# A change to a kernel

A Trainium2 kernel in raw Bass. Each change is traced through the code before it is run; then its result is given, and at the end why.

## The inputs

From the reference program:

~~~python
kernel_name = 'mk_macaron_d1_jaxref_r8_ab15b7'
~~~

The reference program's inputs, by name, type and shape:

~~~text
L0_attn_x: float32 [32, 256, 128]
L0_attn_Wqkv: float32 [384, 128]
L0_attn_bqkv: float32 [384]
L0_attn_Wout: float32 [128, 128]
L0_attn_bout: float32 [128]
L0_attn_proj: float32 [16, 8, 64]
L0_ffn_W1: float32 [128, 512]
L0_ffn_b1: float32 [512]
L0_ffn_W2: float32 [512, 128]
L0_ffn_b2: float32 [128]
L0_ffn_ln_gamma: float32 [128]
L0_ffn_ln_beta: float32 [128]
L0_ffn_Wr: float32 [128, 8]
L0_ffn_br: float32 [8]
~~~

## The kernel

This version passes the check below. Parts that the changes do not touch are left out, as marked.

~~~python
import math
from contextlib import ExitStack
import concourse.bass as bass
from concourse import mybir
F32 = mybir.dt.float32
F16 = mybir.dt.float16
F32R = mybir.dt.float32r
I32 = mybir.dt.int32
ALU = mybir.AluOpType
ACT = mybir.ActivationFunctionType
AX_X = mybir.AxisListType.X
P = 128
# ... lines 13 to 16 left out
class Steps:
    def __init__(self, eng, sem, before):
        self.eng, self.sem, self.before, self.n = eng, sem, before, 0
    def __call__(self, ins):
        self.n += 1
        ins.then_inc(self.sem, 1)
        self.eng.wait_ge(self.sem, self.before + self.n)
def macaron_kernel(nc, x_in, Wqkv, bqkv, Wout, bout, proj, W1, b1, W2, b2, gamma, beta, Wr, br, out):
    B, S, C = x_in.shape
    H, D, M = proj.shape
    FF = W1.shape[1]
    E = Wr.shape[1]
    G = B * S // P
    SUB = 4
    T = SUB * P
    NT = G // SUB
    NSEQ = T // S
    FC = FF // P
# ... lines 35 to 37 left out
    HG = 4
    GROUPS = H // HG
# ... lines 40 to 42 left out
    COPIES = P // (HG * D)
    VW = 32
# ... lines 45 to 48 left out
    with ExitStack() as ctx:
        def sb(name, shape, dt=F32):
            return ctx.enter_context(nc.sbuf_tensor(name, shape, dt))
        def bank(name):
            return ctx.enter_context(nc.psum_tensor(name, [P, 512], F32))
        def sem(name):
            return ctx.enter_context(nc.semaphore(name))
        x = sb("x_all", [P, G, C])
        ident = sb("ident", [P, P])
        causal = sb("causal", [P, AW])
        w1 = [sb("w1_clean", [P, FC, P]), sb("w1_perturbed", [P, FC, P])]
        w2 = [sb("w2_clean", [P, FC, P]), sb("w2_perturbed", [P, FC, P])]
        b1c = [sb("b1_clean", [P, FC]), sb("b1_perturbed", [P, FC])]
        b2c = [sb("b2_clean", [P, 1]), sb("b2_perturbed", [P, 1])]
# ... lines 63 to 78 left out
        w1h = [sb("w1h_clean", [P, FC, P], F32R), sb("w1h_perturbed", [P, FC, P], F32R)]
        w1l = [sb("w1l_clean", [P, FC, P], F32R), sb("w1l_perturbed", [P, FC, P], F32R)]
        wr_g = sb("wr_g", [P, VW])
        beta_wide = sb("beta_wide", [P, P])
        wr_l = sb("wr_l", [P, E])
        logit_b = sb("logit_b", [P, E])
        BITS = 31
        mag = [sb("abs_w1", [P, FF]), sb("abs_w2", [P, FF])]
        ab1 = sb("abs_b1", [P, FC])
        ab2 = sb("abs_b2", [P, 1])
        ab1_row = sb("abs_b1_row", [P, FF])
        ab2_row = sb("abs_b2_row", [P, C])
# ... lines 91 to 97 stand in the diff
        keep = [sb(f"keep{g}", [P, 2], I32) for g in range(2)]
        cnt = [sb(f"cnt{g}", [P, 2], F16) for g in range(2)]
        bits = sb("bits", [P, BITS], I32)
        bits_f = sb("bits_f", [P, BITS])
        n_less = sb("n_less", [P, FC + 1])
        n_more = sb("n_more", [P, FC + 1])
        bn6 = sb("bn6", [P, SUB, 6])
        mv = sb("mean_var", [P, SUB, 2])
        minus_half = sb("minus_half", [P, SUB])
# ... lines 107 to 110 left out
        rstd = sb("rstd", [P, SUB])
        ratio = sb("ratio", [P, SUB])
        rstd2 = sb("rstd2", [P, SUB])
        xn = sb("xn", [P, SUB, C])
# ... lines 115 to 120 stand in the diff
        zmax = sb("zmax", [P, SUB])
        ez = sb("ez", [P, SUB, E])
        esum = sb("esum", [P, SUB])
        etot = sb("etot", [P, SUB])
        erec = sb("erec", [P, SUB])
# ... lines 126 to 136 stand in the diff
        rden = sb("rden", [P, SUB, HG])
        ctxn = sb("ctxn", [P, SUB, C])
        ctxnT = sb("ctxnT", [P, T])
# ... lines 140 to 146 stand in the diff
        L_BANK = bk[6]
        Q_BANK, KEY_BANK = bk[0], bk[1]
        S_BANK = [bk[2], bk[3], bk[4]]
        C_BANK = bk[5]
# ... lines 151 to 156 left out
        x_loaded = sem("x_loaded")
# ... lines 158 to 163 left out
        search_step = sem("search_step")
        mask_ready = sem("mask_ready")
        cnt_psum = sem("cnt_psum")
        cnt_ready = sem("cnt_ready")
        tot_ready = sem("tot_ready")
        b_loaded = sem("b_loaded")
# ... lines 170 to 173 left out
        weights_ready = sem("weights_ready")
# ... lines 175 to 179 left out
        xnT_psum = sem("xnT_psum")
        xnT_ready = sem("xnT_ready")
        xnTh_step = sem("xnTh_step")
        xnT_split = sem("xnT_split")
# ... lines 184 to 188 left out
        b_ready = sem("b_ready")
        ratio_step = sem("ratio_step")
        rstd2_ready = sem("rstd2_ready")
        logT_psum = sem("logT_psum")
        logT_ready = sem("logT_ready")
# ... lines 194 to 199 stand in the diff
        hid_ready = sem("hid_ready")
        hid_used = sem("hid_used")
        y_ready = sem("y_ready")
        ytok_psum = sem("ytok_psum")
        y_added = sem("y_added")
# ... lines 205 to 225 left out
        N_W, N_COLS, N_B, N_X = 3, 7 + COPIES * HG, FC + 3, 5
# ... lines 227 to 229 left out
        def _(sp):
# ... lines 231 to 255 left out
            with sp.Fori(0, NT) as i:
                sp.wait_ge(y_added, 2 * (i + NT) + 3)
                sp.dma_start(out_dram[:, bass.ds(i * SUB, SUB), :], x[:, bass.ds(i * SUB, SUB), :]).then_inc(stored, 16)
            sp.wait_ge(stored, 16 * NT)
        @block.scalar
        def _(act):
            column = lambda v: v.rearrange("(f a) -> f a", a=1)
            row = lambda v, n: v.rearrange("(a c) -> a c", a=1).to_broadcast([P, n])
            for c in range(FC):
                act.dma_start(b1c[0][:, c:c + 1], column(b1[c * P:(c + 1) * P])).then_inc(b_loaded, 16)
            act.dma_start(b2c[0][:, :], column(b2)).then_inc(b_loaded, 16)
            act.dma_start(ab1_row[:, :], row(b1, FF)).then_inc(b_loaded, 16)
            act.dma_start(ab2_row[:, :], row(b2, C)).then_inc(b_loaded, 16)
            for a in range(2):
                act.dma_start(bqk_sb[:, a:a + 1], column(bqkv[a * C:(a + 1) * C])).then_inc(cols_loaded, 16)
            act.dma_start(gamma_sb[:, :], column(gamma)).then_inc(cols_loaded, 16)
            act.dma_start(beta_sb[:, :], column(beta)).then_inc(cols_loaded, 16)
            act.dma_start(bv_rows[:, :], row(bqkv[2 * C:3 * C], C)).then_inc(cols_loaded, 16)
            act.dma_start(bout_rows[:, :], row(bout, C)).then_inc(cols_loaded, 16)
            act.dma_start(br_rows[:, :], row(br, E)).then_inc(cols_loaded, 16)
            def xnT_copy(n):
                act.wait_ge(xnT_psum, n + 1)
                nc.scalar.copy(xnT[:, :], X_BANK[:, :]).then_inc(xnT_ready, 1)
# ... lines 279 to 286 stand in the diff
                    if k >= 4:
                        act.wait_ge(hid_used, K2 * t + k - 3)
                    nc.scalar.activation(hid[k % 4][:, :], H_BANK[k % 3][:, :], ACT.Gelu_apprx_tanh,
                                         bias=b1c[e][:, c:c + 1]).then_inc(hid_ready, 1)
                    if k == 1:
                        act.wait_ge(logT_psum, t + 1)
                        nc.scalar.copy(logT[:, :], L_BANK[:, 0:P]).then_inc(logT_ready, 1)
                    if k == 5:
                        act.wait_ge(hid_used, K2 * t + FC)
                        nc.scalar.activation(yT[0][:, :], Y_BANK[0][:, :], ACT.Identity,
                                             bias=b2c[0][:, 0:1]).then_inc(y_ready, 1)
# ... lines 298 to 303 stand in the diff
                    if p >= 2 and a == 0:
                        act.wait_ge(score_psum, COMBOS * i + 4 * (p - 1))
                    nc.scalar.activation(dst[p % 2][:, :], src[:, :], ACT.Relu).then_inc(feat_ready, 1)
            def qk_high(i, a):
# ... lines 308 to 311 left out
                nc.scalar.activation(qk_part[0][:, a, :], X_BANK[:, :], ACT.Identity,
                                     bias=bqk_sb[:, a:a + 1]).then_inc(qk_high_ready, 1)
            def ctx_copy(i, g):
                act.wait_ge(aw_used, BATCHES * i + NSEQ * (g + 1))
                nc.scalar.copy(ctxT[g % 2][:, :], C_BANK[:, :]).then_inc(ctxT_ready, 1)
            def ctxn_copy(i):
                act.wait_ge(ctxnT_psum, i + 1)
                nc.scalar.copy(ctxnT[:, :], T_BANK[:, :]).then_inc(ctxnT_ready, 1)
            def attn_body(i, n, first, last):
# ... lines 321 to 328 left out
                    if p in (5, 6) and not last:
                        qk_high(i + 1, p - 5)
                if not last:
                    features(i + 1, 0)
# ... lines 333 to 342 stand in the diff
            nc.scalar.copy(wout_t[:, :], bk[0][:, P:2 * P]).then_inc(setup_copied, 1)
# ... lines 344 to 352 stand in the diff
            features(0, 0)
            attn_body(0, NT, True, False)
            with act.Fori(1, NT - 1) as i:
                attn_body(i, i + NT, False, False)
# ... lines 357 to 361 left out
        def _(pool):
            nc.gpsimd.memset(proj_copies[:, :], 0.0).then_inc(proj_zeroed, 1)
            nc.gpsimd.memset(ident[:, :], 0.0).then_inc(const_step, 1)
            nc.gpsimd.memset(causal[:, :], 1.0).then_inc(const_step, 1)
            nc.gpsimd.memset(v_aug[:, :, :, :], 0.0).then_inc(const_step, 1)
            nc.gpsimd.memset(wr_g[:, :], 0.0).then_inc(const_step, 1)
            nc.gpsimd.memset(minus_half[:, :], -0.5).then_inc(const_step, 1)
            nc.gpsimd.memset(eps_tile[:, :], EPS).then_inc(const_step, 1)
            nc.gpsimd.memset(two[:, :, :], 2.0).then_inc(const_step, 1)
            nc.gpsimd.memset(ones16[:, :], 1.0).then_inc(const_step, 1)
# ... lines 372 to 378 left out
            nc.gpsimd.memset(v_aug[:, :, :, D:D + 1], 1.0).then_inc(const_step, 1)
            pool.wait_ge(const_step, 12)
            nc.gpsimd.memset(etot[:, :], 0.0).then_inc(const_ready, 1)
            nc.gpsimd.memset(erec[:, :], 0.0).then_inc(y_added, 1)
            for b in range(BITS):
                nc.gpsimd.memset(bits[:, b:b + 1], 1 << (BITS - 1 - b))
                last = nc.gpsimd.memset(bits_f[:, b:b + 1], float(1 << (BITS - 1 - b)))
            last.then_inc(bits_ready, 1)
            def rstd_pow(n):
                pool.wait_ge(stats_ready, n + 1)
# ... lines 389 to 403 stand in the diff
                xt = x[:, bass.ds(i * SUB, SUB), :]
                nc.gpsimd.tensor_tensor(xt, xt, bout_rows[:, :].unsqueeze(1).to_broadcast([P, SUB, C]),
                                        ALU.add).then_inc(bout_added, 1)
                rstd_pow(n + 1)
            rstd_pow(0)
            pool.wait_ge(w1_loaded, 16)
            nc.gpsimd.tensor_copy(w1h[0][:, :, :], w1[0][:, :, :]).then_inc(w1h_ready, 1)
            pool.wait_ge(w1h_ready, 1)
            nc.gpsimd.tensor_tensor(w1l[0][:, :, :], w1[0][:, :, :], w1h[0][:, :, :].bitcast(F32),
                                    ALU.subtract).then_inc(clean_ready, 1)
# ... lines 414 to 416 left out
            low = slice(P // 2, P)
            nc.gpsimd.tensor_tensor(proj_parts[low, :], proj_copies[low, :], proj_parts[low, :].bitcast(F32),
                                    ALU.subtract).then_inc(feat_w_ready, 1)
            pool.wait_ge(feat_w_ready, 1)
# ... lines 421 to 428 stand in the diff
                ffn_body(i + NT, i + 2 * NT)
        @block.vector
        def _(dve):
# ... lines 432 to 434 left out
            def magnitude(dst, src):
                return V.tensor_scalar(dst.bitcast(I32), src.bitcast(I32), 0x7FFFFFFF, None, ALU.bitwise_and)
# ... lines 437 to 443 left out
            def compare(g):
                for col in range(2):
                    last = V.tensor_scalar(below[g][:, col, :], mag[g][:, :], trial[g][:, col:col + 1].bitcast(F32),
                                           None, ALU.is_lt)
                last.then_inc(mask_ready, 1)
# ... lines 449 to 455 stand in the diff
                for g in range(SUB):
                    V.bn_stats(bn6[:, g, :], x[:, bass.ds(tile * SUB + g, 1), :]).then_inc(stats_step, 1)
                dve.wait_ge(stats_step, SUB * (n + 1))
                V.memset(spare[:, :], 0.0)
# ... lines 460 to 465 stand in the diff
            step = Steps(dve, search_step, 0)
# ... lines 467 to 496 stand in the diff
                    xt = x[:, bass.ds(tile * SUB + g, 1), :]
# ... lines 498 to 510 stand in the diff
                step(V.tensor_reduce(zmax[:, :], z[:, :, :], AX_X, ALU.max))
                V.tensor_tensor(z[:, :, :], z[:, :, :], zmax[:, :].unsqueeze(2).to_broadcast([P, SUB, E]),
# ... lines 513 to 527 stand in the diff
            def scores_masked(i, m, first):
                dve.wait_ge(score_psum, COMBOS * i + m + 1)
                g, b = m // (2 * HG), m // 2 % 2
                if g >= 2 or not first:
                    dve.wait_ge(aw_used, BATCHES * i + NSEQ * (g - 2) + b + 1)
                V.tensor_tensor(aw[m % AW_BUFS][:, :], S_BANK[m % 3][:, 0:AW], causal[:, :], ALU.mult).then_inc(aw_ready, 1)
            def ctx_normalised(i, g):
                dve.wait_ge(ctok_psum, GROUPS * i + g + 1)
                raw = T_BANK[:, :].rearrange("p (s j w) -> p s j w", s=SUB, j=HG)
                step = Steps(dve, norm_ctx_step, 2 * (GROUPS * i + g))
# ... lines 538 to 540 left out
                V.tensor_tensor(part, raw[:, :, :, 0:D], rden[:, :, :].unsqueeze(3).to_broadcast([P, SUB, HG, D]),
                                ALU.mult).then_inc(ctxn_ready, 1)
            def attn_finished(i, tile):
                dve.wait_ge(attn_psum, i + 1)
                dve.wait_ge(bout_added, i + 1)
                xt = x[:, bass.ds(tile * SUB, SUB), :]
                V.tensor_tensor(xt, X_BANK[:, :].rearrange("p (s c) -> p s c", s=SUB), xt, ALU.add).then_inc(attn_added, 1)
            def qk_low(i, a):
                dve.wait_ge(qk_high_ready, 2 * i + a + 1)
                V.scalar_tensor_tensor(out=qk_part[1][:, a, :], in0=X_BANK[:, :], scalar=bqk_sb[:, a:a + 1],
                                       in1=qk_part[0][:, a, :].bitcast(F32), op0=ALU.add,
                                       op1=ALU.subtract).then_inc(qk_low_ready, 1)
# ... lines 553 to 559 left out
            def attn_body(i, n, following, before, last):
                first = before is None
                for s in range(STEPS):
# ... lines 563 to 572 left out
                    if s == 5:
                        dve.wait_ge(xnT_psum, n + 1)
# ... lines 575 to 585 left out
            setup(V.tensor_scalar(wr_g[:, 0:E], wr_sb[:, :], gamma_sb[:, 0:1], LOG2E, ALU.mult, ALU.mult))
            setup(V.tensor_scalar(wr_l[:, :], wr_sb[:, :], LOG2E, None, ALU.mult))
            setup(V.tensor_copy(beta_wide[:, :], beta_sb[:, 0:1].to_broadcast([P, P])))
            split_xnT(0)
# ... lines 590 to 595 stand in the diff
                step(V.tensor_scalar(top, clean, SCALE, None, ALU.mult))
                step(V.scalar_tensor_tensor(out=bot, in0=bot, scalar=-1.0, in1=top, op0=ALU.max, op1=ALU.mult))
                step(V.tensor_tensor(pert, clean, bot, ALU.add))
            def perturb_matrix(g, w):
                step(V.tensor_scalar(mask_top[:, :], mag[g][:, :], found[g][:, 1:2].bitcast(F32), None, ALU.is_ge))
                step(V.tensor_scalar(mask_bot[:, :], mag[g][:, :], found[g][:, 0:1].bitcast(F32), None, ALU.is_le))
                perturb(mask_top[:, :], mask_bot[:, :], w[0][:, :, :].rearrange(flat), w[1][:, :, :].rearrange(flat))
            perturb_matrix(0, w1)
            V.tensor_copy(w1h[1][:, :, :], w1[1][:, :, :]).then_inc(w1h_p_ready, 1)
            dve.wait_ge(w1h_p_ready, 1)
# ... lines 606 to 619 stand in the diff
                step(V.tensor_scalar(mask_top[:, 0:w], n_more[:, cols], float(few), None, ALU.is_le))
# ... lines 621 to 631 stand in the diff
            with dve.Fori(1, NT - 1) as i:
                attn_body(i, i + NT, i + 1, i - 1, False)
            attn_body(NT - 1, 2 * NT - 1, 0, NT - 2, True)
            ctx_normalised(NT - 1, GROUPS - 1)
            attn_finished(NT - 1, NT - 1)
            ffn_body(NT, 2 * NT, 0, 1, None)
            with dve.Fori(1, NT) as i:
                ffn_body(i + NT, i + 2 * NT, i, (i + 1) % NT, i - 1)
            add_expert(2 * NT - 1, 1, NT - 1)
        @block.tensor
# ... lines 642 to 657 stand in the diff
                    last = nc.tensor.transpose(X_BANK[:, g * P:(g + 1) * P], xn[:, g, :], ident[:, :])
                last.then_inc(xnT_psum, 1)
            def mm3(dst, wh, wl):
                mm(dst, wh, xnTh[:, :], start=True, stop=False)
                mm(dst, wh, xnTl[:, :], start=False, stop=False)
                return mm(dst, wl, xnTh[:, :], start=False, stop=True)
            def y_transposed(t, e):
                pe.wait_ge(y_ready, 2 * t + e + 1)
                pe.wait_ge(y_added, 2 * t + e + 1)
                for g in range(SUB):
# ... lines 668 to 673 stand in the diff
                    if k >= 3:
                        pe.wait_ge(hid_ready, K2 * t + k - 2)
                    mm3(H_BANK[k % 3][:, :], w1h[e][:, c, :], w1l[e][:, c, :]).then_inc(hid_psum, 1)
                def output(k):
                    e, c = divmod(k, FC)
                    pe.wait_ge(hid_ready, K2 * t + k + 1)
                    last = mm(Y_BANK[e][:, :], w2[e][:, c, :], hid[k % 4][:, :], start=(c == 0), stop=(c == FC - 1))
                    last.then_inc(hid_used, 1)
# ... lines 682 to 691 stand in the diff
                output(0)
# ... lines 693 to 703 stand in the diff
                    if k == 6:
                        y_transposed(t, 0)
                output(6)
                output(7)
# ... lines 708 to 760 left out
            def context(i, g, b):
# ... lines 762 to 766 left out
                for half in range(2):
                    for j in (1, 2, 3, 0):
# ... lines 769 to 771 left out
                        if half == 0:
                            mm(C_BANK[rows, b * S:(b + 1) * S], keys, scored[:, 0:S], start=True, stop=False,
                               tile_position=(0, j * VW))
# ... lines 775 to 778 left out
            def attn_body(i, n, first, last):
                for s in range(STEPS):
# ... lines 781 to 804 left out
                    if s == 9 and not last:
                        pe.wait_ge(xnT_split, n + 2)
# ... lines 807 to 819 left out
            for a in range(2):
                last = nc.tensor.transpose(bk[0][:, (2 + a) * P:(3 + a) * P], wqkv_sb[:, a, :], ident[:, :])
            last.then_inc(setup_psum, 1)
            pe.wait_ge(setup_step, 7)
            mm(bk[1][:, 64:64 + E], beta_wide[:, :], wr_l[:, :], start=True, stop=True).then_inc(logit_b_psum, 1)
# ... lines 825 to 834 stand in the diff
            qk_projected(0, 0)
            qk_projected(0, 1)
            features(0, 0, True)
            v_projected(0)
# ... lines 839 to 852 left out
def kernel(**inputs):
# ... lines 854 to 862 left out
    shape = arrays["in_L0_attn_x"].shape
# ... lines 864 to 867 left out
~~~

## The check

Each version is built for the chip and then run in the instruction-level simulator with its race detector on. The run must end, and the outputs must be finite and agree with the reference within bounds. A version can fail by a data race, a semaphore race, a deadlock, NaN or inf, wrong values, a read of memory that it has not written, or a refusal by the build. The simulator fills memory that was never written with NaN and refuses most reads of bytes that still belong to an earlier tile.

## Change 1, to the kernel above

~~~diff
--- before.py
+++ after.py
@@ -91,7 +91,7 @@
         below = [sb(f"below{g}", [P, 2, FF], F16) for g in range(2)]
         mask_top = sb("mask_top", [P, FF])
         mask_bot = sb("mask_bot", [P, FF])
-        junk = sb("junk", [P, FF])
+        compared = sb("compared", [P, 2, FC + 1, FF], F16)
         ones16 = sb("ones16", [P, P], F16)
         found = [sb(f"found{g}", [P, 2], I32) for g in range(2)]
         trial = [sb(f"trial{g}", [P, 2], I32) for g in range(2)]
@@ -115,6 +115,11 @@
         xnT = sb("xnT", [P, T])
         xnTh = sb("xnTh", [P, T], F32R)
         xnTl = sb("xnTl", [P, T], F32R)
+        v_aug = sb("v_aug", [P, SUB, H, VW])
+        z_all = sb("z_all", [P, G, E])
+        zmax_all = sb("zmax_all", [P, G])
+        ez_all = sb("ez_all", [P, G, E])
+        rstd2_all = sb("rstd2_all", [P, G])
         two = sb("two", [P, SUB, E])
         logT = sb("logT", [P, P])
         z = sb("z", [P, SUB, E])
@@ -126,11 +131,13 @@
         prob = sb("prob", [P, 2, SUB])
         hid = [sb(f"hid{i}", [P, T]) for i in range(4)]
         yT = [sb(f"yT{i}", [P, T]) for i in range(2)]
+        with ExitStack() as first_ffn:
+            xnT_all = first_ffn.enter_context(nc.sbuf_tensor("xnT_all", [P, NT, T], F32))
+            ytok_all = first_ffn.enter_context(nc.sbuf_tensor("ytok_all", [P, NT, SUB, C], F32))
         qk_part = [sb("qk_high", [P, 2, T], F32R), sb("qk_low", [P, 2, T], F32R)]
         qk_stack = sb("qk_stack", [P, 2, GROUPS, T], F32R)
         qf = [sb(f"qf{i}", [P, T]) for i in range(2)]
         kf = [sb(f"kf{i}", [P, T]) for i in range(2)]
-        v_aug = sb("v_aug", [P, SUB, H, VW])
         aw = [sb(f"aw{i}", [P, AW]) for i in range(AW_BUFS)]
         ctxT = [sb(f"ctxT{i}", [P, T]) for i in range(2)]
         den = sb("den", [P, SUB, HG])
@@ -140,7 +147,8 @@
         bk = [bank(f"bank{i}") for i in range(8)]
         X_BANK = bk[7]
         CNT_BANK = [bk[4], bk[5]]
-        TOT_BANK = [bk[6], bk[7]]
+        TOT = 4
+        TOK_BANK = bk[2]
         H_BANK = [bk[0], bk[1], bk[2]]
         Y_BANK = [bk[3], bk[4]]
         YTOK_BANK = bk[5]
@@ -194,6 +202,14 @@
         z_psum = sem("z_psum")
         z_step = sem("z_step")
         z_ready = sem("z_ready")
+        z_raw_ready = sem("z_raw_ready")
+        z_all_step = sem("z_all_step")
+        z_all_ready = sem("z_all_ready")
+        xnT_kept = sem("xnT_kept")
+        ytok_kept = sem("ytok_kept")
+        again_step = sem("again_step")
+        xnT_split_again = sem("xnT_split_again")
+        bias_step = sem("bias_step")
         ez_ready = sem("ez_ready")
         prob_step = sem("prob_step")
         hid_psum = sem("hid_psum")
@@ -279,8 +295,6 @@
             def ffn_body(t, n):
                 for k in range(K2):
                     e, c = divmod(k, FC)
-                    if k == FC and isinstance(t, int) and t == 0:
-                        act.wait_ge(b_ready, 1)
                     if k == 6:
                         xnT_copy(n + 1)
                     act.wait_ge(hid_psum, K2 * t + k + 1)
@@ -298,6 +312,49 @@
                 act.wait_ge(hid_used, K2 * (t + 1))
                 nc.scalar.activation(yT[1][:, :], Y_BANK[1][:, :], ACT.Identity,
                                      bias=b2c[1][:, 0:1]).then_inc(y_ready, 1)
+            def cnt_copy(b, g):
+                act.wait_ge(cnt_psum, 2 * b + g + 1)
+                nc.scalar.copy(cnt[g][:, :], CNT_BANK[g][:, 0:2]).then_inc(cnt_ready, 1)
+            def ytok_keep(t):
+                act.wait_ge(ytok_psum, t + 1)
+                nc.scalar.copy(ytok_all[:, bass.ds(t, 1), :, :], TOK_BANK[:, :]).then_inc(ytok_kept, 1)
+            def gelu(e, q, k):
+                act.wait_ge(hid_psum, q + k + 1)
+                if e == 1 or not isinstance(q, int):
+                    act.wait_ge(hid_used, q + k - 3)
+                nc.scalar.activation(hid[k][:, :], H_BANK[k % (3 if e else 2)][:, :], ACT.Gelu_apprx_tanh,
+                                     bias=b1c[e][:, k:k + 1]).then_inc(hid_ready, 1)
+            def clean_body(t, first, last):
+                gelu(0, FC * t, 0)
+                gelu(0, FC * t, 1)
+                act.wait_ge(logT_psum, t + 1)
+                nc.scalar.copy(logT[:, :], L_BANK[:, 0:P]).then_inc(logT_ready, 1)
+                if not last:
+                    cnt_copy(2 * t + 1, 0)
+                if not first:
+                    ytok_keep(t - 1)
+                gelu(0, FC * t, 2)
+                act.wait_ge(z_psum, t + 1)
+                nc.scalar.copy(z_all[:, bass.ds(t * SUB, SUB), :],
+                               L_BANK[:, P:2 * P].rearrange("p (g w) -> p g w", g=SUB)[:, :, 0:E]).then_inc(z_raw_ready, 1)
+                if not last:
+                    cnt_copy(2 * t + 1, 1)
+                gelu(0, FC * t, 3)
+                if not last:
+                    cnt_copy(2 * t + 2, 0)
+                    act.wait_ge(xnT_kept, t + 1)
+                    xnT_copy(t + 1)
+                    cnt_copy(2 * t + 2, 1)
+                act.wait_ge(hid_used, FC * (t + 1))
+                nc.scalar.activation(yT[0][:, :], Y_BANK[0][:, :], ACT.Identity, bias=b2c[0][:, 0:1]).then_inc(y_ready, 1)
+            def perturbed_body(t, last):
+                for k in range(FC):
+                    gelu(1, FC * (t + NT), k)
+                if last:
+                    act.wait_ge(xnT_kept, NT)
+                    xnT_copy(NT)
+                act.wait_ge(hid_used, FC * (t + NT + 1))
+                nc.scalar.activation(yT[1][:, :], Y_BANK[1][:, :], ACT.Identity, bias=b2c[1][:, 0:1]).then_inc(y_ready, 1)
             def features(i, p):
                 for a, (src, dst) in enumerate(((Q_BANK, qf), (KEY_BANK, kf))):
                     act.wait_ge(feat_psum, 2 * PAIRS * i + 2 * p + a + 1)
@@ -333,10 +390,6 @@
                 ctx_copy(i, GROUPS - 1)
             act.wait_ge(b_loaded, 16 * N_B)
             nc.scalar.activation(gelu_warm[:, :], b2c[0][:, :], ACT.Gelu_apprx_tanh)
-            with act.Fori(0, BITS) as b:
-                for g in range(2):
-                    act.wait_ge(cnt_psum, 2 * b + g + 1)
-                    nc.scalar.copy(cnt[g][:, :], CNT_BANK[g][:, 0:2]).then_inc(cnt_ready, 1)
             xnT_copy(0)
             act.wait_ge(setup_psum, 1)
             nc.scalar.copy(wv_t[:, :], bk[0][:, 0:P]).then_inc(setup_copied, 1)
@@ -344,9 +397,17 @@
             qk_cols = bk[0][:, 2 * P:4 * P].rearrange("p (a o) -> p a o", a=2)
             nc.scalar.copy(wqk_h[:, :, :], qk_cols).then_inc(setup_copied, 1)
             nc.scalar.copy(wqk_t[:, :, :], qk_cols).then_inc(setup_copied, 1)
-            ffn_body(0, 0)
-            with act.Fori(1, NT) as i:
-                ffn_body(i, i)
+            for g in range(2):
+                cnt_copy(0, g)
+            clean_body(0, True, False)
+            with act.Fori(1, NT - 1) as i:
+                clean_body(i, False, False)
+            clean_body(NT - 1, False, True)
+            ytok_keep(NT - 1)
+            act.wait_ge(b_ready, 1)
+            with act.Fori(0, NT - 1) as i:
+                perturbed_body(i, False)
+            perturbed_body(NT - 1, True)
             act.wait_ge(cols_loaded, 16 * N_COLS)
             qk_high(0, 0)
             qk_high(0, 1)
@@ -389,15 +450,17 @@
                 step = Steps(pool, norm_step, 1 * n)
                 step(nc.gpsimd.tensor_tensor(var_eps[:, :], mv[:, :, 1], eps_tile[:, :], ALU.add))
                 nc.gpsimd.tensor_tensor(rstd[:, :], var_eps[:, :], minus_half[:, :], ALU.pow).then_inc(rstd_ready, 1)
-            def ffn_body(t, n):
+            def second_norm(t, n, dst):
                 pool.wait_ge(rstd_ready, n + 1)
                 step = Steps(pool, ratio_step, 3 * t)
                 step(nc.gpsimd.tensor_tensor(ratio[:, :], mv[:, :, 1], rstd[:, :], ALU.mult))
                 step(nc.gpsimd.tensor_tensor(ratio[:, :], ratio[:, :], rstd[:, :], ALU.mult))
                 step(nc.gpsimd.tensor_tensor(ratio[:, :], ratio[:, :], eps_tile[:, :], ALU.add))
-                nc.gpsimd.tensor_tensor(rstd2[:, :], ratio[:, :], minus_half[:, :], ALU.pow).then_inc(rstd2_ready, 1)
+                nc.gpsimd.tensor_tensor(dst, ratio[:, :], minus_half[:, :], ALU.pow).then_inc(rstd2_ready, 1)
+            def ffn_body(t, n):
+                second_norm(t, n, rstd2[:, :])
                 rstd_pow(n + 1)
-                pool.wait_ge(z_ready, t + 1)
+                pool.wait_ge(z_ready, t - NT + 1)
                 nc.gpsimd.tensor_tensor(ez[:, :, :], two[:, :, :], z[:, :, :], ALU.pow).then_inc(ez_ready, 1)
             def attn_body(i, n):
                 pool.wait_ge(xn_ready, n + 1)
@@ -421,8 +484,20 @@
             pool.wait_ge(setup_copied, 4)
             nc.gpsimd.tensor_tensor(wqk_l[:, :, :], wqk_t[:, :, :], wqk_h[:, :, :].bitcast(F32),
                                     ALU.subtract).then_inc(feat_w_ready, 1)
+            def keep_xnT(t):
+                pool.wait_ge(xnT_ready, t + 1)
+                nc.gpsimd.tensor_copy(xnT_all[:, bass.ds(t, 1), :], xnT[:, :]).then_inc(xnT_kept, 1)
+            with pool.Fori(0, NT - 1) as i:
+                second_norm(i, i, rstd2_all[:, bass.ds(i * SUB, SUB)])
+                keep_xnT(i)
+                rstd_pow(i + 1)
+            keep_xnT(NT - 1)
+            second_norm(NT - 1, NT - 1, rstd2_all[:, (NT - 1) * SUB:NT * SUB])
+            pool.wait_ge(z_all_ready, 1)
             with pool.Fori(0, NT) as i:
-                ffn_body(i, i)
+                nc.gpsimd.tensor_tensor(ez_all[:, bass.ds(i * SUB, SUB), :], two[:, :, :],
+                                        z_all[:, bass.ds(i * SUB, SUB), :], ALU.pow).then_inc(ez_ready, 1)
+            rstd_pow(NT)
             with pool.Fori(0, NT) as i:
                 attn_body(i, i + NT)
             with pool.Fori(0, NT) as i:
@@ -449,7 +524,7 @@
             def accept(g, b, before):
                 dve.wait_ge(tot_ready, before + 1)
                 for col, most in enumerate((changed(C * FF) - 1, C * FF - changed(C * FF))):
-                    last = V.tensor_scalar(keep[g][:, col:col + 1], TOT_BANK[g][:, col:col + 1], float(most),
+                    last = V.tensor_scalar(keep[g][:, col:col + 1], CNT_BANK[g][:, TOT + col:TOT + col + 1], float(most),
                                            bits_f[:, bass.ds(b, 1)], ALU.is_le, ALU.mult)
                 return last
             def stats(n, tile):
@@ -460,6 +535,15 @@
                 for g in range(SUB):
                     last = V.bn_aggr(mv[:, g, :], bn6[:, g, :])
                 last.then_inc(stats_ready, 1)
+            dve.wait_ge(b_loaded, 16 * N_B)
+            for dst, src in ((ab1, b1c[0]), (ab2, b2c[0]), (ab1_row, ab1_row), (ab2_row, ab2_row)):
+                magnitude(dst[:, :], src[:, :]).then_inc(bias_step, 1)
+            dve.wait_ge(bias_step, 4)
+            for c in range(FC + 1):
+                one, every = (ab1[:, c:c + 1], ab1_row) if c < FC else (ab2[:, 0:1], ab2_row)
+                for way, (n_, op) in enumerate(((n_less, ALU.is_lt), (n_more, ALU.is_gt))):
+                    V.tensor_scalar(compared[:, way, c, 0:every.shape[1]], every[:, :], one, None, op, ALU.add,
+                                    accum_out=n_[:, c:c + 1]).then_inc(bias_step, 1)
             dve.wait_ge(x0_loaded, 16)
             stats(0, 0)
             dve.wait_ge(bits_ready, 1)
@@ -467,30 +551,31 @@
             for g in range(2):
                 step(V.tensor_tensor(trial[g][:, :], found[g][:, :], bits[:, 0:1].to_broadcast([P, 2]), ALU.bitwise_or))
                 compare(g)
-            with dve.Fori(1, BITS) as b:
-                step = Steps(dve, search_step, 6 * (b - 1) + 2)
+            def search_round(b, g):
+                step = Steps(dve, search_step, 6 * (b - 1) + 2 + 3 * g)
+                step(accept(g, b - 1, 2 * (b - 1) + g))
+                step(V.scalar_tensor_tensor(out=trial[g][:, :], in0=keep[g][:, :], scalar=bits[:, bass.ds(b, 1)],
+                                            in1=found[g][:, :], op0=ALU.bitwise_or, op1=ALU.bitwise_or))
+                compare(g)
+                V.tensor_tensor(found[g][:, :], found[g][:, :], keep[g][:, :], ALU.bitwise_or).then_inc(search_step, 1)
+            def search_end():
+                step = Steps(dve, search_step, 6 * (BITS - 1) + 2)
                 for g in range(2):
-                    step(accept(g, b - 1, 2 * (b - 1) + g))
-                    step(V.scalar_tensor_tensor(out=trial[g][:, :], in0=keep[g][:, :], scalar=bits[:, bass.ds(b, 1)],
-                                                in1=found[g][:, :], op0=ALU.bitwise_or, op1=ALU.bitwise_or))
-                    compare(g)
-                    step.n += 1
-                    V.tensor_tensor(found[g][:, :], found[g][:, :], keep[g][:, :], ALU.bitwise_or).then_inc(search_step, 1)
-            step = Steps(dve, search_step, 6 * (BITS - 1) + 2)
-            for g in range(2):
-                step(accept(g, BITS - 1, 2 * (BITS - 1) + g))
-                step(V.tensor_tensor(found[g][:, :], found[g][:, :], keep[g][:, :], ALU.bitwise_or))
+                    step(accept(g, BITS - 1, 2 * (BITS - 1) + g))
+                    step(V.tensor_tensor(found[g][:, :], found[g][:, :], keep[g][:, :], ALU.bitwise_or))
             def normalise(n, tile):
                 dve.wait_ge(rstd_ready, n + 1)
                 for g in range(SUB):
                     last = V.tensor_scalar(xn[:, g, :], x[:, bass.ds(tile * SUB + g, 1), :], mv[:, g, 0:1],
                                            rstd[:, g:g + 1], ALU.subtract, ALU.mult)
                 last.then_inc(xn_ready, 1)
+            def split(src, step, count, split_ready):
+                V.tensor_copy(xnTh[:, :], src).then_inc(step, 1)
+                dve.wait_ge(step, count)
+                V.tensor_tensor(xnTl[:, :], src, xnTh[:, :].bitcast(F32), ALU.subtract).then_inc(split_ready, 1)
             def split_xnT(n):
                 dve.wait_ge(xnT_ready, n + 1)
-                V.tensor_copy(xnTh[:, :], xnT[:, :]).then_inc(xnTh_step, 1)
-                dve.wait_ge(xnTh_step, n + 1)
-                V.tensor_tensor(xnTl[:, :], xnT[:, :], xnTh[:, :].bitcast(F32), ALU.subtract).then_inc(xnT_split, 1)
+                split(xnT[:, :], xnTh_step, n + 1, xnT_split)
             def add_expert(t, e, tile):
                 dve.wait_ge(ytok_psum, 2 * t + e + 1)
                 for g in range(SUB):
@@ -498,13 +583,73 @@
                     last = V.scalar_tensor_tensor(out=xt, in0=YTOK_BANK[:, g * P:(g + 1) * P],
                                                   scalar=prob[:, e, g:g + 1], in1=xt, op0=ALU.mult, op1=ALU.add)
                 last.then_inc(y_added, 1)
+            def probabilities(t, powers):
+                dve.wait_ge(ez_ready, t + 1)
+                step = Steps(dve, prob_step, 4 * t)
+                step(V.tensor_reduce(esum[:, :], powers[:, :, 1:E], AX_X, ALU.add))
+                step(V.tensor_tensor(etot[:, :], esum[:, :], powers[:, :, 0], ALU.add))
+                step(V.reciprocal(erec[:, :], etot[:, :]))
+                V.scalar_tensor_tensor(out=prob[:, 0, :], in0=powers[:, :, 0], scalar=0.5, in1=erec[:, :],
+                                       op0=ALU.mult, op1=ALU.mult)
+                step(V.scalar_tensor_tensor(out=prob[:, 1, :], in0=esum[:, :], scalar=0.5, in1=erec[:, :],
+                                            op0=ALU.mult, op1=ALU.mult))
+            def clean_body(t):
+                search_round(2 * t + 1, 0)
+                dve.wait_ge(rstd2_ready, t + 1)
+                stats(t + 1, t + 1)
+                search_round(2 * t + 1, 1)
+                dve.wait_ge(xnT_psum, t + 1)
+                normalise(t + 1, t + 1)
+                search_round(2 * t + 2, 0)
+                search_round(2 * t + 2, 1)
+                dve.wait_ge(hid_psum, FC * (t + 1))
+                split_xnT(t + 1)
+            def logits_shifted():
+                dve.wait_ge(z_raw_ready, NT)
+                dve.wait_ge(rstd2_ready, NT)
+                step = Steps(dve, z_all_step, 0)
+                za = z_all[:, :, :]
+                step(V.tensor_tensor(za, za, rstd2_all[:, :].unsqueeze(2).to_broadcast([P, G, E]), ALU.mult))
+                step(V.tensor_tensor(za, za, logit_b[:, :].unsqueeze(1).to_broadcast([P, G, E]), ALU.add))
+                step(V.tensor_reduce(zmax_all[:, :], za, AX_X, ALU.max))
+                V.tensor_tensor(za, za, zmax_all[:, :].unsqueeze(2).to_broadcast([P, G, E]),
+                                ALU.subtract).then_inc(z_all_ready, 1)
+            def split_again(t):
+                split(xnT_all[:, bass.ds(t, 1), :].rearrange("p a t -> p (a t)"), again_step, t + 1, xnT_split_again)
+            def add_perturbed(t):
+                dve.wait_ge(ytok_psum, NT + t + 1)
+                dve.wait_ge(y_added, 2 * t + 2)
+                for g in range(SUB):
+                    xt = x[:, bass.ds(t * SUB + g, 1), :]
+                    last = V.scalar_tensor_tensor(out=xt, in0=YTOK_BANK[:, g * P:(g + 1) * P],
+                                                  scalar=prob[:, 1, g:g + 1], in1=xt, op0=ALU.mult, op1=ALU.add)
+                last.then_inc(y_added, 1)
+            def perturbed_body(t, first, last):
+                if not first:
+                    add_perturbed(t - 1)
+                if last:
+                    stats(NT, 0)
+                probabilities(t, ez_all[:, bass.ds(t * SUB, SUB), :])
+                if last:
+                    dve.wait_ge(xnT_psum, NT)
+                    normalise(NT, 0)
+                dve.wait_ge(hid_psum, FC * (t + NT + 1))
+                if last:
+                    split_xnT(NT)
+                else:
+                    split_again(t + 1)
+                for g in range(SUB):
+                    xt = x[:, bass.ds(t * SUB + g, 1), :]
+                    done = V.scalar_tensor_tensor(out=xt, in0=ytok_all[:, bass.ds(t, 1), g, :],
+                                                  scalar=prob[:, 0, g:g + 1], in1=xt, op0=ALU.mult, op1=ALU.add)
+                done.then_inc(y_added, 1)
             def ffn_body(t, n, tile, following, before):
                 if before is not None:
                     add_expert(t - 1, 1, before)
                 dve.wait_ge(rstd2_ready, t + 1)
                 stats(n + 1, following)
                 dve.wait_ge(z_psum, t + 1)
-                step = Steps(dve, z_step, 3 * t)
+                step = Steps(dve, z_step, 3 * (t - NT))
                 raw = L_BANK[:, P:2 * P].rearrange("p (g w) -> p g w", g=SUB)[:, :, 0:E]
                 step(V.tensor_tensor(z[:, :, :], raw, rstd2[:, :].unsqueeze(2).to_broadcast([P, SUB, E]), ALU.mult))
                 step(V.tensor_tensor(z[:, :, :], z[:, :, :], logit_b[:, :].unsqueeze(1).to_broadcast([P, SUB, E]), ALU.add))
@@ -513,15 +658,7 @@
                                 ALU.subtract).then_inc(z_ready, 1)
                 dve.wait_ge(xnT_psum, n + 1)
                 normalise(n + 1, following)
-                dve.wait_ge(ez_ready, t + 1)
-                step = Steps(dve, prob_step, 4 * t)
-                step(V.tensor_reduce(esum[:, :], ez[:, :, 1:E], AX_X, ALU.add))
-                step(V.tensor_tensor(etot[:, :], esum[:, :], ez[:, :, 0], ALU.add))
-                step(V.reciprocal(erec[:, :], etot[:, :]))
-                V.scalar_tensor_tensor(out=prob[:, 0, :], in0=ez[:, :, 0], scalar=0.5, in1=erec[:, :],
-                                       op0=ALU.mult, op1=ALU.mult)
-                step(V.scalar_tensor_tensor(out=prob[:, 1, :], in0=esum[:, :], scalar=0.5, in1=erec[:, :],
-                                            op0=ALU.mult, op1=ALU.mult))
+                probabilities(t, ez[:, :, :])
                 dve.wait_ge(hid_psum, K2 * (t + 1))
                 split_xnT(n + 1)
                 add_expert(t, 0, tile)
@@ -590,6 +727,10 @@
             dve.wait_ge(logit_b_psum, 1)
             V.scalar_tensor_tensor(out=logit_b[:, :], in0=br_rows[:, :], scalar=LOG2E, in1=bk[1][:, 64:64 + E],
                                    op0=ALU.mult, op1=ALU.add).then_inc(logit_b_copied, 1)
+            dve.wait_ge(x_loaded, 16 * N_X)
+            with dve.Fori(0, NT - 1) as i:
+                clean_body(i)
+            search_end()
             step = Steps(dve, perturb_step, 0)
             def perturb(top, bot, clean, pert):
                 step(V.scalar_tensor_tensor(out=bot, in0=top, scalar=-2.0, in1=bot, op0=ALU.mult, op1=ALU.add))
@@ -606,14 +747,7 @@
             V.tensor_tensor(w1l[1][:, :, :], w1[1][:, :, :], w1h[1][:, :, :].bitcast(F32), ALU.subtract).then_inc(weights_ready, 1)
             perturb_matrix(1, w2)
             V.memset(spare[:, :], 0.0).then_inc(weights_ready, 1)
-            dve.wait_ge(b_loaded, 16 * N_B)
-            for dst, src in ((ab1, b1c[0]), (ab2, b2c[0]), (ab1_row, ab1_row), (ab2_row, ab2_row)):
-                step(magnitude(dst[:, :], src[:, :]))
-            for c in range(FC + 1):
-                one, every = (ab1[:, c:c + 1], ab1_row) if c < FC else (ab2[:, 0:1], ab2_row)
-                for n_, op in ((n_less, ALU.is_lt), (n_more, ALU.is_gt)):
-                    step(V.tensor_scalar(junk[:, 0:every.shape[1]], every[:, :], one, None, op, ALU.add,
-                                         accum_out=n_[:, c:c + 1]))
+            dve.wait_ge(bias_step, 4 + 2 * (FC + 1))
             for cols, clean, pert, n_b in ((slice(0, FC), b1c[0], b1c[1], FF), (slice(FC, FC + 1), b2c[0], b2c[1], C)):
                 w = clean.shape[1]
                 few = changed(n_b) - 1
@@ -621,11 +755,14 @@
                 step(V.tensor_scalar(mask_bot[:, 0:w], n_less[:, cols], float(few), None, ALU.is_le))
                 perturb(mask_top[:, 0:w], mask_bot[:, 0:w], clean[:, :], pert[:, :])
             V.memset(spare[:, :], 0.0).then_inc(b_ready, 1)
-            dve.wait_ge(x_loaded, 16 * N_X)
-            ffn_body(0, 0, 0, 1, None)
-            with dve.Fori(1, NT) as i:
-                ffn_body(i, i, i, (i + 1) % NT, i - 1)
-            add_expert(NT - 1, 1, NT - 1)
+            dve.wait_ge(hid_psum, FC * NT)
+            split_again(0)
+            logits_shifted()
+            perturbed_body(0, True, False)
+            with dve.Fori(1, NT - 1) as i:
+                perturbed_body(i, False, False)
+            perturbed_body(NT - 1, False, True)
+            add_perturbed(NT - 1)
             qk_low(0, 0)
             qk_low(0, 1)
             attn_body(0, NT, 1, None, False)
@@ -642,16 +779,16 @@
         def _(pe):
             mm = nc.tensor.matmul
             pe.wait_ge(const_ready, 1)
-            with pe.Fori(0, BITS) as b:
-                for g in range(2):
-                    pe.wait_ge(mask_ready, 2 * b + g + 1)
-                    for col in range(2):
-                        for c in range(FC):
-                            last = mm(CNT_BANK[g][:, col:col + 1], below[g][:, col, c * P:(c + 1) * P],
-                                      ones16[:, 0:1], start=(c == 0), stop=(c == FC - 1))
-                    last.then_inc(cnt_psum, 1)
-                    pe.wait_ge(cnt_ready, 2 * b + g + 1)
-                    mm(TOT_BANK[g][:, 0:2], ones16[:, :], cnt[g][:, :], start=True, stop=True).then_inc(tot_ready, 1)
+            def count(b, g):
+                pe.wait_ge(mask_ready, 2 * b + g + 1)
+                for col in range(2):
+                    for c in range(FC):
+                        last = mm(CNT_BANK[g][:, col:col + 1], below[g][:, col, c * P:(c + 1) * P],
+                                  ones16[:, 0:1], start=(c == 0), stop=(c == FC - 1))
+                last.then_inc(cnt_psum, 1)
+            def total(b, g):
+                pe.wait_ge(cnt_ready, 2 * b + g + 1)
+                mm(CNT_BANK[g][:, TOT:TOT + 2], ones16[:, :], cnt[g][:, :], start=True, stop=True).then_inc(tot_ready, 1)
             def xn_transposed(n):
                 pe.wait_ge(xn_ready, n + 1)
                 for g in range(SUB):
@@ -668,6 +805,81 @@
                     last = nc.tensor.transpose(YTOK_BANK[:, g * P:(g + 1) * P], yT[e][:, g * P:(g + 1) * P],
                                                ident[:, :])
                 last.then_inc(ytok_psum, 1)
+            def logits():
+                for g in range(SUB):
+                    last = mm(L_BANK[g * VW:(g + 1) * VW, 0:P], wr_g[:, :], xnT[:, g * P:(g + 1) * P], start=True,
+                              stop=True, tile_position=(0, g * VW))
+                last.then_inc(logT_psum, 1)
+            def clean_transposed(t):
+                pe.wait_ge(y_ready, t + 1)
+                for g in range(SUB):
+                    last = nc.tensor.transpose(TOK_BANK[:, g * P:(g + 1) * P], yT[0][:, g * P:(g + 1) * P], ident[:, :])
+                last.then_inc(ytok_psum, 1)
+            def clean_body(t, first, last):
+                def hidden(k):
+                    if k >= 2:
+                        pe.wait_ge(hid_ready, FC * t + k - 1)
+                    mm3(H_BANK[k % 2][:, :], w1h[0][:, k, :], w1l[0][:, k, :]).then_inc(hid_psum, 1)
+                def output(k):
+                    pe.wait_ge(hid_ready, FC * t + k + 1)
+                    mm(Y_BANK[0][:, :], w2[0][:, k, :], hid[k][:, :], start=(k == 0), stop=(k == FC - 1)).then_inc(hid_used, 1)
+                pe.wait_ge(xnT_split, t + 1)
+                hidden(0)
+                hidden(1)
+                logits()
+                if not last:
+                    count(2 * t + 1, 0)
+                if not first:
+                    clean_transposed(t - 1)
+                hidden(2)
+                if not last:
+                    total(2 * t + 1, 0)
+                pe.wait_ge(logT_ready, t + 1)
+                nc.tensor.transpose(L_BANK[:, P:2 * P], logT[:, :], ident[:, :]).then_inc(z_psum, 1)
+                output(0)
+                if not last:
+                    count(2 * t + 1, 1)
+                hidden(3)
+                if not last:
+                    total(2 * t + 1, 1)
+                output(1)
+                if not last:
+                    count(2 * t + 2, 0)
+                    xn_transposed(t + 1)
+                    total(2 * t + 2, 0)
+                output(2)
+                if not last:
+                    count(2 * t + 2, 1)
+                output(3)
+                if not last:
+                    total(2 * t + 2, 1)
+            def perturbed_body(t, first, last):
+                def hidden(k):
+                    if k == 3:
+                        pe.wait_ge(hid_ready, FC * (t + NT) + 1)
+                    mm3(H_BANK[k % 3][:, :], w1h[1][:, k, :], w1l[1][:, k, :]).then_inc(hid_psum, 1)
+                def output(k):
+                    pe.wait_ge(hid_ready, FC * (t + NT) + k + 1)
+                    mm(Y_BANK[1][:, :], w2[1][:, k, :], hid[k][:, :], start=(k == 0), stop=(k == FC - 1)).then_inc(hid_used, 1)
+                pe.wait_ge(xnT_split_again, t + 1)
+                hidden(0)
+                hidden(1)
+                if not first:
+                    perturbed_transposed(t - 1)
+                hidden(2)
+                output(0)
+                hidden(3)
+                output(1)
+                if last:
+                    xn_transposed(NT)
+                output(2)
+                output(3)
+            def perturbed_transposed(t):
+                pe.wait_ge(y_ready, NT + t + 1)
+                pe.wait_ge(y_added, 2 * t + 1)
+                for g in range(SUB):
+                    last = nc.tensor.transpose(YTOK_BANK[:, g * P:(g + 1) * P], yT[1][:, g * P:(g + 1) * P], ident[:, :])
+                last.then_inc(ytok_psum, 1)
             def ffn_body(t, n, first):
                 def hidden(k):
                     e, c = divmod(k, FC)
@@ -682,10 +894,7 @@
                 pe.wait_ge(xnT_split, n + 1)
                 hidden(0)
                 hidden(1)
-                for g in range(SUB):
-                    last = mm(L_BANK[g * VW:(g + 1) * VW, 0:P], wr_g[:, :], xnT[:, g * P:(g + 1) * P],
-                              start=True, stop=True, tile_position=(0, g * VW))
-                last.then_inc(logT_psum, 1)
+                logits()
                 if not first:
                     y_transposed(t - 1, 1)
                 hidden(2)
@@ -693,11 +902,7 @@
                 pe.wait_ge(logT_ready, t + 1)
                 nc.tensor.transpose(L_BANK[:, P:2 * P], logT[:, :], ident[:, :]).then_inc(z_psum, 1)
                 for k in range(3, K2):
-                    if k == FC and isinstance(t, int) and t == 0:
-                        pe.wait_ge(weights_ready, 1)
                     hidden(k)
-                    if k == 6 and isinstance(t, int) and t == 0:
-                        pe.wait_ge(weights_ready, 2)
                     if k == 5:
                         xn_transposed(n + 1)
                     output(k - 2)
@@ -825,10 +1030,21 @@
             pe.wait_ge(clean_ready, 1)
             pe.wait_ge(setup_copied, 4)
             pe.wait_ge(logit_b_copied, 1)
-            ffn_body(0, 0, True)
-            with pe.Fori(1, NT) as i:
-                ffn_body(i, i, False)
-            y_transposed(NT - 1, 1)
+            for g in range(2):
+                count(0, g)
+                total(0, g)
+            clean_body(0, True, False)
+            with pe.Fori(1, NT - 1) as i:
+                clean_body(i, False, False)
+            clean_body(NT - 1, False, True)
+            clean_transposed(NT - 1)
+            pe.wait_ge(weights_ready, 2)
+            pe.wait_ge(ytok_kept, NT)
+            perturbed_body(0, True, False)
+            with pe.Fori(1, NT - 1) as i:
+                perturbed_body(i, False, False)
+            perturbed_body(NT - 1, False, True)
+            perturbed_transposed(NT - 1)
             pe.wait_ge(y_added, 2 * NT + 1)
             pe.wait_ge(feat_w_ready, 2)
             pe.wait_ge(xnT_split, NT + 1)
~~~

### Trace

1. The hunks in order.
- `junk` becomes `compared` [P,2,FC+1,FF] F16.
- `v_aug` moves up; `z_all`, `zmax_all`, `ez_all`, `rstd2_all` are new.
- `xnT_all` and `ytok_all` live in an inner `first_ffn` stack that closes before `qk_part`, `qk_stack`, `qf` and the rest are allocated.
- `TOT_BANK` goes; totals sit in `CNT_BANK` columns 4:6; `TOK_BANK` = bk[2].
- Eight semaphores are added.
- ACT: `cnt_copy`, `ytok_keep`, `gelu`, `clean_body`, `perturbed_body` replace the search loop and the first FFN.
- Pool: `second_norm`, `keep_xnT`, and an `ez_all` loop.
- DVE: bias comparisons move first, the search is cut into `search_round`, and both FFN passes are new.
- PE: `count`/`total` are split and interleaved with clean tiles, then perturbed tiles run.

2. Does the search still run every round? `clean_body(t)` runs rounds 2t+1 and 2t+2 for t=0..NT-2, which reaches 2NT-2. `search_end` waits `tot_ready` 61 and 62 for BITS=31, so NT must be 16. The printed lines do not give NT directly, but this design fits 16: G=64, T=512. Round 0 is counted before the tiles, giving 31 rounds and 62 totals. The search ends evenly.

3. `search_step` counts: the two initial trials give 2. Round b, g=0 starts at 6(b-1)+2, takes two waited steps and one unwaited; g=1 starts 3 later. Round 1 ends at 8 and round 2 starts at 6+2=8. `search_end` starts at 182 = 6·30+2. The unwaited `found` write is covered by the next step's wait, since counts only grow.

4. Count and total now share a bank: can an engine read it while PE writes? `count(b,g)` waits `mask_ready`, which follows DVE's waited `accept` of the previous total. `total` waits `cnt_ready`, so ACT has read the counts. The `start=True` of the total clears only bits, as the Trainium skill's PSUM page states, and every count group is complete by then. `below[g]` is rewritten only after `tot_ready`, hence after its matmuls. No overlap exists.

5. Other banks in the clean pass: H uses bk0 and bk1, TOK bk2, Y bk3, counts bk4 and bk5, L bk6, X bk7, all disjoint. Setup use of bk0 and bk1 closes with `setup_copied` 4 and `logit_b_copied` 1. L_BANK needs care: PE does not wait `z_raw_ready` before the next `logits()`. ACT queues the z copy before `gelu(3)`, and PE's `output(3)` waits `hid_ready` 4t+4; ScalarE is strict FIFO, so the copy is finished. TOK_BANK is rewritten in tile t after `y_ready` t, whose ACT instruction follows `ytok_keep(t-2)`.

6. Can clean tile 0 deadlock? PE: hidden 0, 1, logits, `count(1,0)` waits mask 3; DVE gives it after `tot_ready` 1. `total(1,0)` waits `cnt_ready` 3; ACT gives it after gelu 0, 1 and logT. The z transpose needs `logT_ready` 1. `output(0)`, then `count(1,1)` waits mask 4, which needs `rstd2_ready` 1 from Pool. `hidden(3)` waits `hid_ready` 2; `total(1,1)` waits 4, after gelu 2 and z. `count(2,0)` waits mask 5: DVE has normalised tile 1 by then, needing `rstd_pow(1)`, after `keep_xnT(0)` and `stats(1)`, both available. `xn_transposed(1)`, `total(2,0)` on `cnt_ready` 5, after gelu 3. `xnT_copy(1)` waits `xnT_kept` 1 and `xnT_psum` 2. Then cnt 6, outputs 2 and 3, and `hid_used` 4. The trip closes; a middle trip shifts every value by equal amounts (4 counts, 4 hidden).

7. The last clean tile has integer q=60, so `gelu` skips its `hid_used` wait. Is hid[0] still being read? ACT ended tile 14 with `act.wait_ge(hid_used, FC * (t + 1))` = 60, so every output matmul has finished. The skip is harmless.

8. Is `xnT_all` complete before `split_again`? DVE has no direct `xnT_kept` wait. Tiles 0 to 14 pass through ACT's `xnT_kept` wait, then `xnT_ready`, then DVE's split. Tile 15 is kept by Pool before `second_norm(NT-1)`; `logits_shifted` waits `rstd2_ready` 16, and per-core FIFO means each core finished the copy first. `split_again(15)` comes in perturbed trip 14. Covered. `ytok_all` reads follow `hid_psum` 68 and up, behind PE's `ytok_kept` NT.

9. Perturbed trips: `y_added` begins at 1. Trip 0 makes 2; trip 1 adds `add_perturbed(0)` for 3 and its clean part for 4. `perturbed_transposed(0)` waits 1, `(1)` waits 3, the read of the previous YTOK. `add_perturbed(t)` waits 2t+2, the same tile's clean part. The final value is 33, which PE waits as 2NT+1. bk4 and bk5 pass from counts to Y and YTOK behind `weights_ready` 2, set after `search_end`; bk2 behind `ytok_kept`. H_BANK[0] in `hidden(3)` waits `hid_ready` of gelu 0. Trip 15: DVE `stats(16,0)` lets Pool's `rstd_pow(16)` run; normalise, `xn_transposed(16)`, ACT copy after gelu 3, then split. No cycle.

10. Counts handed to the second FFN: hid semaphores 128 = K2·16, `logT` and `z_psum` 16, `y_ready` and `ytok_psum` 32, `xnT_psum` 33, `prob_step` 64, `ez_ready` 16. `z_ready` and `z_step` start at 0, and both users subtract NT. They match.

11. Do the reused bytes race? `qk_part` is written by ACT and DVE on X_BANK projections, which PE issues only after `y_added` 33. Last reads of `xnT_all` and `ytok_all` precede it. `v_aug`, memset early by Pool, was moved out of the reuse region. Some first writes of the attention buffers stand in omitted lines, and no printed one is early.

12. Space: the new pair is 64 KiB per partition, `compared` about 10 KiB, x 32 KiB; the visible remainder is some 60 KiB, well below 208 KiB.

13. Operands. `compared` is F16 but holds 0 and 1, while `accum_out` columns stay F32; slices are distinct, and `bias_step` 14 = 4+2·5 is awaited. GpSimd reads only SBUF. `ytok_keep` copies [P,512] into [P,1,4,128]: element counts agree and the destination is contiguous, though the Trainium skill does not say how a builder treats the ranks. Existing `add_expert` mixes [P,1,C] with [P,C], a weaker form of the same.

14. Bias moved ahead: `b_loaded` 16·7 matches seven DMAs, and `b_ready` still gates `b1c[1]`.

15. Weighing: no fault was found. The riskiest new access is `split_again(15)` on `xnT_all`, closed by `dve.wait_ge(rstd2_ready, NT)`. Residual doubt lies in the rank mismatch, the F16 accumulate output and use of released tensors. A pass is forecast.

Verdict before the run: it passes the check (chance of passing: 77 in 100).

### Result

The version passed the check.

## Why change 1 passed

A near version failed with a data race:

~~~text
RaceCondition: Single-core race (core 0)
READ(x_all) without proper synchronization with prior op WRITE(x_all) which is DVE instruction #676, but this READ is only synchronized with DVE instructions through #675.
Prior Instruction I-1268 : DVE TensorScalarPtr out=[dt.float32@x_all_set:[[8192, 128], [1, 128]]] in=[dt.float32@ytok_all_set:[[8192, 128], [1, 128]], dt.float32@prob_set:[[8, 128], [1, 1]], dt.float32@x_all_set:[[8192, 128], [1, 128]]] op0=AluOpType.mult reverse0=False op1=AluOpType.add reverse1=False apply_transpose=False is_tensor_scalar_addr=False is_scalar_tensor_tensor=True is_tensor_tensor_scan=False negate_second_output=False 
[cut]
~~~

From that version to this one:

~~~diff
--- before.py
+++ after.py
@@ -619,4 +619,5 @@
             def add_perturbed(t):
                 dve.wait_ge(ytok_psum, NT + t + 1)
+                dve.wait_ge(y_added, 2 * t + 2)
                 for g in range(SUB):
                     xt = x[:, bass.ds(t * SUB + g, 1), :]
~~~

In `perturbed_body(t)` DVE adds the clean expert into `x` for tile t. The next trip opens with `add_perturbed(t)`, a DVE read of those rows. `ytok_psum` does not order the two: `perturbed_transposed(t)` waits only `pe.wait_ge(y_added, 2 * t + 1)`, a value reached before tile t's clean add finishes.

What holds it is `dve.wait_ge(y_added, 2 * t + 2)`. The `erec` memset gives 1, tile 0's clean add gives 2, `add_perturbed(0)` gives 3, tile 1's clean add gives 4, so 2t + 2 means tile t's clean add is complete.

The near version lacks only that line. Its message names a write of `x_all` whose inputs are `ytok_all` and `prob`, which is the clean add, with the read synchronized only through #675, not #676. The reading instruction is cut off; it is likely `add_perturbed`.

The deciding rule, that DVE program order does not make a read-after-write safe, is stated by the Trainium skill's VectorE page and matches the message. The kept `ffn_body` path orders the same pair through PE: `y_transposed(t, 1)` waits `2 * t + e + 1`, which is 2t + 2, before the `ytok_psum` that `add_expert` awaits.

The trace in hindsight. Step 9 decided it: "`add_perturbed(t)` waits 2t+2, the same tile's clean part" is the line the near version lacks. The counts 1, 2, 3, 4 and 33 recount correctly. Step 15 put the greatest risk at `split_again(15)`, though the near version failed at the step 9 wait.

Step 2 inferred NT = 16 from BITS = 31; the message's 8192-element row, 64 by 128, agrees. Step 11 rested partly on left-out lines, and step 12's "some 60 KiB" is an estimate. The pass settles for build and simulator the rank mismatch in `ytok_keep`, the F16 comparison output, the space and the released tensors; no chip run is shown.

To carry over. When one accumulation is split into two DVE read-modify-writes of the same rows, check that the second waits on a semaphore value that cannot be reached before the first is complete, directly or through another engine's wait, or that an explicit drain stands between them. A PE wait that used to carry that order may now ask for a smaller count.
